# A change to a kernel

A Trainium2 kernel in raw Bass. Each change is traced through the code before it is run; then its result is given, and at the end why.

## The inputs

From the reference program:

~~~python
kernel_name = 'mk_adj_resnorm_d2_adj_r2_a75b9e'
~~~

The reference program's inputs, by name, type and shape:

~~~text
x: float32 [2048, 512]
adj: float32 [2048, 2048]
L0_gnn_W: float32 [8, 512, 64]
L0_gnn_a1: float32 [8, 64]
L0_gnn_a2: float32 [8, 64]
L0_gnn_W1: float32 [256, 512]
L0_gnn_b1: float32 [256]
L0_gnn_W2: float32 [128, 256]
L0_gnn_b2: float32 [128]
L0_gnn_W3: float32 [256, 128]
L0_gnn_b3: float32 [256]
L0_gnn_W4: float32 [512, 256]
L0_gnn_b4: float32 [512]
L1_gnn_rel_pair_index: int32 [10000, 2]
L1_gnn_Wq: float32 [512, 512]
L1_gnn_bq: float32 [512]
L1_gnn_Wk: float32 [512, 512]
L1_gnn_bk: float32 [512]
~~~

## The kernel

This version passes the check below. Parts that the changes do not touch are left out, as marked.

~~~python
import concourse.bass as bass
from concourse import mybir
from contextlib import ExitStack
F32 = mybir.dt.float32
BF16 = mybir.dt.bfloat16
I32 = mybir.dt.int32
ALU = mybir.AluOpType
ACT = mybir.ActivationFunctionType
AX = mybir.AxisListType
P = 128
N, F, H, DH = 2048, 512, 8, 64
NT = N // P
KT = F // P
BLK = 512
NB = N // BLK
TI = BLK // P
E1, E2, E3 = 256, 128, 256
EDGES = 10000
ET = 80
EP = EDGES // ET
TRASH = N * N
CH = 8
SPAN = 78.0
LOW = -44.0
EPS = 1e-5
DIAG = 1e-7
NP_BUF = 4
RING = 4
def build(nc, a):
    ds = bass.ds
    with ExitStack() as ctx:
        def sb(name, shape, dt=F32):
            return ctx.enter_context(nc.sbuf_tensor(name, shape, dt))
        def sem(name):
            return ctx.enter_context(nc.semaphore(name))
        def dram(name, shape, dt=F32):
            return nc.dram_tensor(name, shape, dt).ap()
        r_dram = dram("r_dram", (NB * H, BLK))
        f_dram = dram("f_dram", (ET, P))
# ... lines 40 to 44 left out
        adjT = sb("adjT", [P, NT, N], BF16)
        U = sb("U", [P, NT, H, DH])
        xs = U[:, :, :, :].rearrange("p j h d -> p j (h d)")
        WT = sb("WT", [P, 52, P])
        arena = sb("arena", [P, 15872])
        ED = sb("ED", [P, NT, H])
# ... lines 51 to 63 left out
        cst = sb("cst", [P, 4])
        adj_sum = sb("adj_sum", [P, NT])
        adj_diag = sb("adj_diag", [P, NT])
        pairs = sb("pairs", [P, 2 * ET], I32)
        eid = sb("eid", [P, ET], I32)
        sub_i = sb("sub_i", [P, ET], I32)
        obj_i = sb("obj_i", [P, ET], I32)
        fn_i = sb("fn_i", [P, ET], I32)
        tidx = sb("tidx", [P, ET], I32)
        didx = sb("didx", [P, ET], I32)
        t_got = sb("t_got", [P, ET], I32)
        ef = sb("ef", [P, 8, ET])
        sub_f, obj_f, fn_f, ft_f, trash_f, ok_f, live, adj_got = (ef[:, k, :] for k in range(8))
        stats = sb("stats", [P, NT, 6])
        var = sb("var", [P, NT, 2])
        rstd = sb("rstd", [P, NT])
        carrier = sb("carrier", [P, 1])
        adj_raw = [arena[:, 2048 * u:2048 * u + 2048] for u in range(2)]
        adj_b = [arena[:, 4096 + 1024 * u:5120 + 1024 * u].bitcast(BF16) for u in range(2)]
        x_in = [arena[:, 6144 + 512 * u:6656 + 512 * u] for u in range(2)]
        xT = [arena[:, 7168 + 512 * u:7680 + 512 * u] for u in range(2)]
        W_in = arena[:, 8704:10752].rearrange("p (k n) -> p k n", k=KT)
        a_in = [arena[:, 10752 + 512 * u:11264 + 512 * u] for u in range(2)]
        wa_tmp = arena[:, 11776:12288]
        s_row = arena[0:H, 8704:10752]
        d_row = arena[0:H, 10752:12800]
        d_lim = sb("d_lim", [H, 4])
        d_diag = sb("d_diag", [H, H])
        f_row = arena[0:ET, 12800:12928]
        pair_rows = adjT[:, 0:10, :].rearrange("p a n -> p (a n)").bitcast(F32)
        raw = U[:, :, :, :].rearrange("p j h d -> p (j h d)")
        w_raw = raw[:, 0:2560]
        W1r = w_raw[:, 0:1024].rearrange("p (o n) -> p o n", o=2)
        W2r = w_raw[:, 1024:1280]
        W3r = w_raw[:, 1280:1536].rearrange("p (o n) -> p o n", o=2)
        W4r = w_raw[:, 1536:2560].rearrange("p (o n) -> p o n", o=4)
        Wqr = arena[:, 12928:14976].rearrange("p (o n) -> p o n", o=4)
        Wkr = WT[:, 36:52, :].rearrange("p t n -> p (t n)").rearrange("p (o n) -> p o n", o=4)
        chunks = ([(W1r[:, o, k * P:(k + 1) * P]) for k in range(4) for o in range(2)]
# ... lines 103 to 149 left out
        Z = tab[:, 464:592]
# ... lines 151 to 160 left out
        A = [arena[:, 512 * u:512 * u + 512] for u in range(4)]
# ... lines 162 to 164 left out
        ps = ctx.enter_context(nc.psum_tensor("ps", [P, 8, 512], F32))
        psb = ps[:, :, :].rearrange("p b n -> p (b n)").bitcast(BF16).rearrange("p (b n) -> p b n", b=8)
        consts = sem("consts")
        pairs_in = sem("pairs_in")
        w_in = sem("w_in")
        wqk_in = sem("wqk_in")
        wqk_ps = sem("wqk_ps")
        wqk_sb = sem("wqk_sb")
        wh_in = sem("wh_in")
        small_in = sem("small_in")
        b4_in_s = sem("b4_in_s")
        bqk_in = sem("bqk_in")
        x_res_in = sem("x_res_in")
        dve_own = sem("dve_own")
        fn_ready = sem("fn_ready")
        fn_ps = sem("fn_ps")
        f_row_ready = sem("f_row_ready")
        f_out = sem("f_out")
        f_in = sem("f_in")
        idx_ready = sem("idx_ready")
        wa_ready = sem("wa_ready")
        wt_ps = sem("wt_ps")
        wt_sb = sem("wt_sb")
        x_in_s = [sem(f"x_in_s{u}") for u in range(2)]
        xT_ps = sem("xT_ps")
        xT_sb = sem("xT_sb")
        wh_ps = sem("wh_ps")
        wh_sb = sem("wh_sb")
        e_sb = sem("e_sb")
        rows_ps = sem("rows_ps")
        rows_sb = sem("rows_sb")
        d_ready = sem("d_ready")
        d_ps = sem("d_ps")
        shift_ready = sem("shift_ready")
        r_arg = sem("r_arg")
        r_ready = sem("r_ready")
        ed_ready = sem("ed_ready")
        u_ready = sem("u_ready")
        adj_in = [sem(f"adj_in{u}") for u in range(2)]
        adj_cast = sem("adj_cast")
        dve_loop = sem("dve_loop")
        adj_dg = sem("adj_dg")
        adj_ps = sem("adj_ps")
        adj_sb = sem("adj_sb")
        r_out = sem("r_out")
        r_in = [sem(f"r_in{u}") for u in range(2)]
        P_ready = sem("P_ready")
        P_free = sem("P_free")
        us_ready = sem("us_ready")
        bank_set = sem("bank_set")
        den_ready = sem("den_ready")
        rden_ready = sem("rden_ready")
        att_ev = sem("att_ev")
        b4_added = sem("b4_added")
        min_ready = sem("min_ready")
        exp_ready = sem("exp_ready")
        enc_ready = sem("enc_ready")
        z1_ps, z1_sb = sem("z1_ps"), sem("z1_sb")
        z2_ps, z2_sb = sem("z2_ps"), sem("z2_sb")
        z3_ps, z3_sb = sem("z3_ps"), sem("z3_sb")
# ... lines 225 to 231 left out
        x1_kept = sem("x1_kept")
        x1T_ps, x1T_sb = sem("x1T_ps"), sem("x1T_sb")
        qk_ps = sem("qk_ps")
        qk_sb = sem("qk_sb")
# ... lines 236 to 260 left out
        t9_ready = sem("t9_ready")
        w_ready = sem("w_ready")
        g9_ps = sem("g9_ps")
        v_sum = sem("v_sum")
        v_ready = sem("v_ready")
        d_out = sem("d_out")
        d_slot = [sem(f"d_slot{u}") for u in range(4)]
        A_tmp = sem("A_tmp")
        A_ready = sem("A_ready")
        A_free = sem("A_free")
        o_ev = sem("o_ev")
        o_st, o_var, o_ln, o_rstd, o_norm = sem("o_st"), sem("o_var"), sem("o_ln"), sem("o_rstd"), sem("o_norm")
        out_dma = [sem(f"out_dma{t}") for t in range(TI)]
        credits = ([(s, 2) for s in (wt_sb, xT_sb, wh_ps, wh_sb, e_sb, enc_ready, oh_used, obT_sb,
                                     mg_sb, v_ready)]
                   + [(adj_sb, 3), (adj_dg, 1), (att_ev, 1), (z1_sb, 4), (qk_sb, 2), (x1T_sb, 2), (x1_kept, 2), (P_free, NP_BUF), (A_ready, 4), (A_free, 4), (o_ev, 8)]
                   + [(s, 16) for s in qk_dma + out_dma])
        CHUNKS = ET // CH
        WB = 5
        block = ctx.enter_context(nc.Block())
        @block.sync
        def _(sp):
            sp.wait_ge(consts, 1)
            sp.dma_start(pairs[0:EP, :], a["pairs"].rearrange("(p t) c -> p (t c)", t=ET)).then_inc(pairs_in, 16)
            for k in range(KT):
                sp.dma_start(W_in[:, k, :].rearrange("p (h d) -> p h d", h=H),
                             a["W"][:, k * P:(k + 1) * P, :].rearrange("h p d -> p h d")).then_inc(wh_in, 16)
            for u, name in enumerate(("a1", "a2")):
                sp.dma_start(a_in[u], a[name].rearrange("h d -> (h d)").partition_broadcast(P)).then_inc(wh_in, 16)
            for u in range(2):
                sp.dma_start(x_in[u], a["x"][u * P:(u + 1) * P, :]).then_inc(x_in_s[u], 16)
            sp.dma_start(W1r, a["W1"].rearrange("(o p) n -> p o n", p=P)).then_inc(w_in, 16)
            sp.dma_start(W2r, a["W2"]).then_inc(w_in, 16)
            sp.dma_start(W3r, a["W3"].rearrange("(o p) n -> p o n", p=P)).then_inc(w_in, 16)
            sp.dma_start(W4r, a["W4"].rearrange("(o p) n -> p o n", p=P)).then_inc(w_in, 16)
            for c, name, n in ((0, "b1", 2), (2, "b2", 1), (3, "b3", 2)):
                for o in range(n):
                    sp.dma_start(bcol[:, c + o:c + o + 1],
                                 a[name][o * P:(o + 1) * P].unsqueeze(1)).then_inc(small_in, 16)
            sp.dma_start(b4_row[:, :], a["b4"].partition_broadcast(P)).then_inc(b4_in_s, 16)
            for w, name in enumerate(("bq", "bk")):
                sp.dma_start(bqk[:, w, :], a[name].partition_broadcast(P)).then_inc(bqk_in, 16)
            for u in range(2):
                sp.dma_start(adj_raw[u], a["adj"][u * P:(u + 1) * P, :]).then_inc(adj_in[u], 16)
            sp.wait_ge(f_row_ready, 1)
            sp.dma_start(f_dram, f_row).then_inc(f_out, 16)
            sp.wait_ge(f_out, 16)
            sp.dma_start(pair_rows, f_dram.rearrange("t e -> (t e)").partition_broadcast(P)).then_inc(f_in, 16)
            sp.dma_start(Wqr, a["Wq"].rearrange("(o p) n -> p o n", p=P)).then_inc(wqk_in, 16)
            sp.dma_start(Wkr, a["Wk"].rearrange("(o p) n -> p o n", p=P)).then_inc(wqk_in, 16)
            def load_x(i, u):
                sp.wait_ge(xT_ps, i + (u - 1))
                sp.dma_start(x_in[u], a["x"][ds((i + u) * P, P), :]).then_inc(x_in_s[u], 16)
            def load_adj(i, u):
                sp.wait_ge(adj_cast, i + (u - 1))
                sp.dma_start(adj_raw[u], a["adj"][ds((i + u) * P, P), :]).then_inc(adj_in[u], 16)
            with sp.Fori(1, NT // 4 + 1) as i_:
                for u in range(2):
                    load_x(i_ * 2, u)
            with sp.Fori(1, NT // 4) as i_:
                for u in range(2):
                    load_x(i_ * 2 + NT // 2, u)
                    load_adj(i_ * 2, u)
            with sp.Fori(NT // 4, NT // 2) as i_:
                for u in range(2):
                    load_adj(i_ * 2, u)
            sp.wait_ge(r_ready, 1)
            r_view = r_dram.rearrange("(g b u) n -> g u b n", b=NB, u=2)
            for h in range(H):
                sp.dma_start(r_view[h // 2, h % 2].unsqueeze(0),
                             s_row[h:h + 1, :].rearrange("p (b n) -> p b n", b=NB)).then_inc(r_out, 16)
            sp.wait_ge(r_out, 16 * H)
            for u in range(2):
                sp.dma_start(r_b[u], r_dram[u, :].partition_broadcast(P)).then_inc(r_in[u], 16)
            for k in range(4):
                sp.dma_start(d_dram[(60 + k) * P * BLK:(61 + k) * P * BLK, :].rearrange("(p m n) o -> p m (n o)", m=4, n=P),
                             zero[:, 0:P].unsqueeze(1).broadcast_to([P, 4, P])).then_inc(zeroed, 16)
            with sp.Fori(0, (NB * H - 2) // 2) as g_:
                g = g_ * 2
                for u in range(2):
                    sp.wait_ge(P_ready, (g + (u + 1)) * NT)
                    sp.dma_start(r_b[u], r_dram[ds(g + (u + 2), 1), :].rearrange("o n -> (o n)").partition_broadcast(P)
                                 ).then_inc(r_in[u], 16)
                for k in range(4):
# ... lines 345 to 348 left out
            with sp.Fori(0, NT) as t:
                for w, dst in enumerate((q_dram, k_dram)):
                    sp.wait_ge(qk_sb, t * 2 + (w + 3))
                    sp.dma_start(dst[ds(t * P, P), :], qk_out[w]).then_inc(qk_dma[w], 16)
            sp.wait_ge(c_row_ready, 1)
            sp.dma_start(c_dram, c_row).then_inc(c_out, 16)
            sp.wait_ge(c_out, 16)
            sp.dma_start(c_b, c_dram.rearrange("t p -> (t p)").partition_broadcast(P)).then_inc(c_in, 16)
            sp.wait_ge(d_out, 16 * ET)
            dj = d_dram[0:N * N, :].rearrange("(j i) o -> j (i o)", i=N)
            with sp.Fori(0, NB) as b:
                with sp.Fori(0, NT // 4) as jq:
                    for u in range(4):
                        sp.wait_ge(A_ready, b * NT + jq * 4 + (u + 1))
                        sp.dma_start(d_in[u], dj[ds((jq * 4 + u) * P, P), ds(b * BLK, BLK)]).then_inc(d_slot[u], 16)
            for w in range(2):
# ... lines 365 to 368 left out
        def _(pool):
# ... lines 370 to 386 left out
            for s, n in credits:
                pool.sem_inc(s, n)
            pool.wait_ge(idx_ready, 1)
            pool.wait_ge(consts, 13)
            for t in range(ET):
# ... lines 392 to 405 left out
            for w in range(2):
                pool.wait_ge(qk_dma[w], 16 * (NT + 1))
            pool.wait_ge(x1_kept, NT + 2)
            pool.wait_ge(sq_done, 2 * NT)
            for t in range(ET):
# ... lines 411 to 427 left out
        def _(pe):
# ... lines 429 to 441 left out
            def x_transposed(i):
                for u in range(2):
                    pe.wait_ge(x_in_s[u], i * 8 + 16)
                    pe.wait_ge(xT_sb, i + (u + 1))
                    for k in range(KT):
                        last = tr(ps[:, 2 + u, k * P:(k + 1) * P], x_in[u][:, k * P:(k + 1) * P], ident[:, :])
                    last.then_inc(xT_ps, 1)
            def x_products(i):
                for u in range(2):
                    pe.wait_ge(xT_sb, i + (u + 3))
                    pe.wait_ge(wh_sb, i + (u + 1))
                    pe.wait_ge(e_sb, i + (u + 1))
                    for k in range(KT):
                        mm(ps[:, 4 + u, :], xT[u][:, k * P:(k + 1) * P], W_in[:, k, :], start=(k == 0), stop=(k == KT - 1))
                    for k in range(KT):
                        last = mm(ps[:, 6 + u, 0:2 * H], xT[u][:, k * P:(k + 1) * P], Wa[:, k, :],
                                  start=(k == 0), stop=(k == KT - 1))
                    last.then_inc(wh_ps, 1)
            def adj_transposed(i, u):
                pe.wait_ge(adj_cast, i + (u + 1))
                for half in range(2):
                    pe.wait_ge(adj_sb, (i + u) * 2 + (half + 2))
                    for k in range(8):
                        j = half * 8 + k
                        last = tr(psb[:, half, k * P:(k + 1) * P], adj_b[u][:, j * P:(j + 1) * P], identb[:, :])
                    last.then_inc(adj_ps, 1)
            with pe.Fori(0, NT // 4) as i_:
                x_transposed(i_ * 2)
                x_products(i_ * 2)
            pe.wait_ge(wt_sb, 2 + WB)
            with pe.Fori(0, NT // 4) as i_:
                x_transposed(i_ * 2 + NT // 2)
                adj_transposed(i_ * 2, 0)
                x_products(i_ * 2 + NT // 2)
                adj_transposed(i_ * 2, 1)
            pe.wait_ge(e_sb, 2 + NT)
            pe.wait_ge(wh_sb, 2 + NT)
# ... lines 479 to 488 left out
            pe.wait_ge(rows_sb, 8)
            pe.wait_ge(wqk_in, 32)
            for first in (4 * WB + 16, 4 * WB):
                for k in range(16):
                    last = tr(ps[:, 2 + k // 4, (k % 4) * P:(k % 4 + 1) * P], chunks[first + k], ident[:, :])
                last.then_inc(wqk_ps, 1)
                with pe.Fori(*((NT // 4, 3 * NT // 8) if first > 4 * WB else (3 * NT // 8, NT // 2))) as i_:
                    for u in range(2):
                        adj_transposed(i_ * 2, u)
                pe.wait_ge(wqk_sb, 4 if first > 4 * WB else 8)
            for k in range(8):
                last = mm(ps[:, 2 + k // 4, (k % 4) * P:(k % 4 + 1) * P], ones[:, :], ones[:, :], start=True, stop=True)
            last.then_inc(bank_set, 1)
            with pe.Fori(0, H // 2) as hp:
                with pe.Fori(0, NB // 2) as b2:
                    for v in range(2):
                        m = hp * NB + b2 * 2 + v
                        pe.wait_ge(att_ev, m * 2 + 1)
                        for u in range(2):
                            pe.wait_ge(us_ready, hp * 4 + (2 * u + 2))
                            for j in range(NT):
                                pe.wait_ge(P_ready, m * (2 * NT) + (u * NT + j + 1))
                                mm(ps[:, 2 * v + u, :], Us[u][:, j, :], Pw[j % NP_BUF], start=(j == 0),
                                   stop=(j == NT - 1)).then_inc(P_free, 1)
            with pe.Fori(0, NB // 2) as b2:
                for v in range(2):
                    b = b2 * 2 + v
                    pe.wait_ge(enc_ready, b * 4 + 6)
                    for o in range(2):
                        pe.wait_ge(z1_sb, b * 2 + (o + 1))
                        for k in range(KT):
                            last = mm(ps[:, 4 + 2 * v + o, :], W1T[k][:, o * P:(o + 1) * P],
                                      encT[:, k, ds(b * BLK, BLK)], start=(k == 0), stop=(k == KT - 1))
                        last.then_inc(z1_ps, 1)
            for b in range(NB):
                pe.wait_ge(z1_sb, 4 + 2 * b + 2)
                for k in range(2):
                    last = mm(ps[:, b % 2, :], W2T[k], z1T[:, k, b * BLK:(b + 1) * BLK], start=(k == 0), stop=(k == 1))
                last.then_inc(z2_ps, 1)
                if b >= 1:
                    pe.wait_ge(z2_sb, b)
            pe.wait_ge(z1_sb, 4 + 2 * NB)
            for b in range(NB):
                pe.wait_ge(z2_sb, b + 1)
# ... lines 533 to 549 left out
            def x1_transposed(t, u):
                pe.wait_ge(x1_ready, t + 1)
                pe.wait_ge(x1T_sb, t + 1)
                for k in range(KT):
                    last = tr(ps[:, 2 + u, k * P:(k + 1) * P], y[u][:, k * P:(k + 1) * P], ident[:, :])
                last.then_inc(x1T_ps, 1)
            def q_and_k(t, u, more=True):
                pe.wait_ge(x1T_sb, t + 3)
                for w, wT in enumerate((WqT, WkT)):
                    pe.wait_ge(qk_sb, t * 2 + (w + 1))
                    for k in range(KT):
                        last = mm(ps[:, 4 + w, :], x1T[u][:, k * P:(k + 1) * P], wT[k],
                                  start=(k == 0), stop=(k == KT - 1))
                    last.then_inc(qk_ps, 1)
                    if w == 0 and more:
                        x1_transposed(t + 1, 1 - u)
# ... lines 566 to 611 left out
            with pe.Fori(0, (CHUNKS) // 2) as c_:
                c = c_ * 2
                for u in range(2):
# ... lines 615 to 620 left out
                    last.then_inc(g9_ps, 1)
            pe.wait_ge(x1_kept, NT + 2)
            pe.wait_ge(v_ready, 2 + CHUNKS)
            pe.wait_ge(c_row_ready, 1)
            with pe.Fori(0, (NB) // 2) as b_:
                b = b_ * 2
                for v in range(2):
                    pe.wait_ge(o_ev, (b + v) * 4 + 4)
                    for j in range(NT):
                        pe.wait_ge(A_ready, (b + v) * NT + (4 + j + 1))
                        for t in range(TI):
                            last = mm(ps[:, 4 * v + t, :], A[j % 4][:, t * P:(t + 1) * P], xs[:, j, :],
                                      start=(j == 0), stop=(j == NT - 1))
                        last.then_inc(A_free, 1)
        @block.scalar
        def _(act):
            fn = nc.scalar.activation
            act.wait_ge(fn_ps, 1)
            nc.scalar.copy(f_row, ps[0:ET, 7, 0:P]).then_inc(f_row_ready, 1)
            for g in range(WB):
                act.wait_ge(wt_ps, g + 1)
                nc.scalar.copy(WT[:, 4 * g:4 * g + 4, :].rearrange("p t n -> p (t n)"), ps[:, g % 2, :]).then_inc(wt_sb, 1)
            def x_copies(i):
                for u in range(2):
                    act.wait_ge(xT_ps, i + (u + 1))
                    act.wait_ge(wh_ps, i + (u + 1))
                    nc.scalar.copy(xT[u], ps[:, 2 + u, :]).then_inc(xT_sb, 1)
            def wh_copies(i):
                for u in range(2):
                    act.wait_ge(wh_ps, i + (u + 3))
                    nc.scalar.copy(U[:, ds(i + u, 1), :, :].rearrange("p o h d -> p (o h d)"),
                                   ps[:, 4 + u, :]).then_inc(wh_sb, 1)
                    nc.scalar.copy(e_col[:, ds(i + u, 1), :], ps[:, 6 + u, 0:2 * H]).then_inc(e_sb, 1)
            def adj_cast_and_sum(i, u):
                act.wait_ge(adj_in[u], i * 8 + 16)
                act.wait_ge(adj_sb, (i + u) * 2 + 1)
                fn(adj_b[u], adj_raw[u], ACT.Copy, accum_out=adj_sum[:, ds(i + u, 1)]).then_inc(adj_cast, 1)
            with act.Fori(0, NT // 4) as i_:
                x_copies(i_ * 2)
                wh_copies(i_ * 2)
            with act.Fori(0, NT // 4) as i_:
                x_copies(i_ * 2 + NT // 2)
                for u in range(2):
                    adj_cast_and_sum(i_ * 2, u)
                wh_copies(i_ * 2 + NT // 2)
            for g in range(4):
                act.wait_ge(rows_ps, g + 1)
                nc.scalar.copy(s_row[:, g * BLK:(g + 1) * BLK], ps[0:H, 2 + 2 * (g % 2), :]).then_inc(rows_sb, 1)
                nc.scalar.copy(d_row[:, g * BLK:(g + 1) * BLK], ps[0:H, 3 + 2 * (g % 2), :]).then_inc(rows_sb, 1)
            act.wait_ge(shift_ready, 1)
            fn(ED[:, :, :], e_col[:, :, H:2 * H], ACT.Exp).then_inc(ed_ready, 1)
            fn(q_col[:, :, :], e_col[:, :, H:2 * H], ACT.Exp, scale=-0.8).then_inc(ed_ready, 1)
            for step, tile in enumerate((36, 20)):
                act.wait_ge(wqk_ps, step + 1)
                for g in range(4):
                    nc.scalar.copy(WT[:, tile + 4 * g:tile + 4 * g + 4, :].rearrange("p t n -> p (t n)"),
                                   ps[:, 2 + g, :]).then_inc(wqk_sb, 1)
                if step == 1:
                    act.wait_ge(r_arg, 1)
                    fn(s_row, s_row, ACT.Exp, scale=0.8).then_inc(r_ready, 1)
                with act.Fori((2 + step) * NT // 8, (3 + step) * NT // 8) as i_:
                    for u in range(2):
                        adj_cast_and_sum(i_ * 2, u)
            act.wait_ge(u_ready, NT)
            act.wait_ge(r_out, 16 * H)
            def sources(hp, u):
                h = hp * 2 + u
                nc.scalar.copy(Us[u][:, :, u * DH:u * DH + DH], U[:, :, ds(h, 1), :].rearrange("p j o d -> p (j o) d")).then_inc(us_ready, 1)
                nc.scalar.copy(Us[u][:, :, (1 - u) * DH:(2 - u) * DH], ED[:, :, ds(h, 1)].broadcast_to([P, NT, DH])).then_inc(us_ready, 1)
            def denominators(m, v):
                act.wait_ge(P_free, m * (2 * NT) + NP_BUF)
                act.wait_ge(att_ev, m * 2 + 1)
                nc.scalar.copy(den[0:DH, :], ps[DH:P, 2 * (1 - v), :]).then_inc(den_ready, 1)
                nc.scalar.copy(den[DH:P, :], ps[0:DH, 2 * (1 - v) + 1, :]).then_inc(den_ready, 1)
            def pair_denominators(hp):
                with act.Fori(0, NB // 2) as b2:
                    for v in range(2):
                        denominators(hp * NB + b2 * 2 + v, v)
# ... lines 699 to 701 left out
            with act.Fori(0, H // 2 - 1) as hp:
                pair_denominators(hp)
                for u in range(2):
                    act.wait_ge(P_free, hp * (NB * 2 * NT) + ((NB * 2 - 1 + u) * NT + NP_BUF))
                    sources(hp + 1, u)
            pair_denominators(H // 2 - 1)
            def elu_exp(b):
                for k in range(KT):
                    act.wait_ge(min_ready, b * 4 + (k + 1))
                    fn(ebuf[:, k % 2, :], ebuf[:, k % 2, :], ACT.Exp).then_inc(exp_ready, 1)
            elu_exp(0)
            denominators(H // 2 * NB, 0)
# ... lines 714 to 716 left out
            with act.Fori(0, NB // 2) as b2:
                for v in range(2):
                    b = b2 * 2 + v
                    for o in range(2):
                        act.wait_ge(z1_ps, b * 2 + (o + 1))
                        fn(z1T[:, o, ds(b * BLK, BLK)], ps[:, 4 + 2 * v + o, :], ACT.Relu,
                           bias=bcol[:, o:o + 1]).then_inc(z1_sb, 1)
            for b in range(NB):
                act.wait_ge(z2_ps, b + 1)
                fn(z2T[:, b * BLK:(b + 1) * BLK], ps[:, b % 2, :], ACT.Relu, bias=bcol[:, 2:3]).then_inc(z2_sb, 1)
            for b in range(NB):
                for o in range(2):
# ... lines 729 to 731 left out
            act.wait_ge(var_ready, NT)
            fn(rstd[:, :], var[:, :, 1], ACT.Ln, bias=cst[:, 0:1]).then_inc(ln_ready, 1)
            act.wait_ge(ln_ready, 1)
            fn(rstd[:, :], rstd[:, :], ACT.Exp, scale=-0.5).then_inc(rstd_ready, 1)
            with act.Fori(0, NT // 2) as t2:
                for u in range(2):
                    t = t2 * 2 + u
                    act.wait_ge(x1T_ps, t + 1)
                    nc.scalar.copy(x1T[u], ps[:, 2 + u, :]).then_inc(x1T_sb, 1)
                    nc.scalar.copy(xs[:, ds(t, 1), :], y[u]).then_inc(x1_kept, 1)
            act.wait_ge(sq_ready, 1)
            fn(glob[0:1, 2:3], glob[0:1, 2:3], ACT.Ln).then_inc(g1_ready, 1)
            act.wait_ge(g_all, 1)
            fn(glob[:, 5:6], ps[:, 3, 0:1], ACT.Exp, scale=0.5).then_inc(bound_ready, 1)
            act.wait_ge(beta_ready, 1)
            with act.Fori(0, CHUNKS) as c:
# ... lines 748 to 753 left out
            act.wait_ge(lse_arg, 1)
            fn(base, base, ACT.Ln).then_inc(lse_ready, 1)
            act.wait_ge(m_ready, 1)
            fn(dterm, Z, ACT.Exp, scale=-1.0, bias=cst[:, 2:3]).then_inc(tabs_ready, 1)
            fn(base, Z, ACT.Exp, scale=-1.0).then_inc(tabs_ready, 1)
            act.wait_ge(p_arg, 1)
            fn(m_e, m_e, ACT.Exp).then_inc(p_exp, 1)
            act.wait_ge(c_ps, 1)
            nc.scalar.copy(c_row, ps[0:NT, 0, 0:P]).then_inc(c_row_ready, 1)
            with act.Fori(0, NB) as b:
                act.wait_ge(o_var, b * TI + TI)
                fn(rstd[:, 0:TI], var[:, 0:TI, 1], ACT.Ln, bias=cst[:, 0:1]).then_inc(o_ln, 1)
                act.wait_ge(o_ln, b + 1)
                fn(rstd[:, 0:TI], rstd[:, 0:TI], ACT.Exp, scale=-0.5).then_inc(o_rstd, 1)
                for t in range(TI):
                    act.wait_ge(o_norm, b * 4 + (t + 1))
                    act.dma_start(a["out"][ds((b * 4 + t) * P, P), :], o_buf[t]).then_inc(out_dma[t], 16)
        @block.vector
        def _(dve):
            v = nc.vector
            own = [0]
            def own_step(ins):
                own[0] += 1
                ins.then_inc(dve_own, 1)
                dve.wait_ge(dve_own, own[0])
# ... lines 779 to 788 left out
            own[0] += 1
            own_step(v.tensor_scalar(ft_f, obj_f, float(N), None, ALU.mult))
            own_step(v.tensor_tensor(ft_f, ft_f, sub_f, ALU.add))
            own_step(v.tensor_scalar(fn_f, sub_f, float(N), None, ALU.mult))
            v.tensor_tensor(fn_f, fn_f, obj_f, ALU.add).then_inc(fn_ready, 1)
            dve.wait_ge(fn_ready, 1)
            own_step(v.tensor_copy(fn_i[:, :], fn_f))
            own_step(v.tensor_scalar(trash_f, trash_f, float(TRASH), None, ALU.add))
            dve.wait_ge(wh_in, 16 * 6)
            for k in range(KT):
                for w in range(2):
                    own_step(v.tensor_tensor(wa_tmp, W_in[:, k, :], a_in[w], ALU.mult))
                    v.tensor_reduce(Wa[:, k, w * H:(w + 1) * H], wa_tmp.rearrange("p (h d) -> p h d", h=H),
                                    AX.X, ALU.add).then_inc(wa_ready, 1)
                    dve.wait_ge(wa_ready, 2 * k + w + 1)
            dve.wait_ge(f_in, 16)
            for t in range(ET):
                own_step(v.scalar_tensor_tensor(out=junk0, in0=pair_rows[:, t * P:(t + 1) * P],
                                                scalar=fn_f[:, t:t + 1], in1=tri, op0=ALU.is_equal, op1=ALU.mult,
                                                accum_out=live[:, t:t + 1]))
            own_step(v.tensor_scalar(live, live, 0.5, None, ALU.is_lt))
            own_step(v.tensor_tensor(ok_f, ok_f, live, ALU.mult))
            own_step(v.tensor_tensor(live, fn_f, trash_f, ALU.subtract))
            own_step(v.tensor_tensor(live, live, ok_f, ALU.mult))
            own_step(v.tensor_tensor(live, live, trash_f, ALU.add))
            v.tensor_copy(tidx[:, :], live).then_inc(idx_ready, 1)
            def adj_copies(i, u):
                dve.wait_ge(adj_cast, i + (u + 1))
                dve.wait_ge(adj_dg, i + (u + 1))
                v.scalar_tensor_tensor(out=junk0, in0=adj_b[u].rearrange("p (j n) -> p j n", n=P)[:, ds(i + u, 1), :]
                                       .rearrange("p o n -> p (o n)"), scalar=1.0, in1=identb[:, :], op0=ALU.mult,
                                       op1=ALU.mult, accum_out=adj_diag[:, ds(i + u, 1)]).then_inc(adj_dg, 1)
                for half in range(2):
                    dve.wait_ge(adj_ps, (i + u) * 2 + (half + 1))
                    v.tensor_copy(adjT[:, half * 8:half * 8 + 8, ds((i + u) * P, P)],
                                  psb[:, half, :].rearrange("p (j n) -> p j n", n=P)).then_inc(adj_sb, 1)
            with dve.Fori(0, NT // 4) as i_:
                for u in range(2):
                    adj_copies(i_ * 2, u)
            dve.wait_ge(rows_sb, 8)
            own_step(v.tensor_reduce(d_lim[:, 0:1], d_row, AX.X, ALU.max))
            own_step(v.tensor_reduce(d_lim[:, 1:2], d_row, AX.X, ALU.min))
            own_step(v.tensor_tensor(d_lim[:, 2:3], d_lim[:, 0:1], d_lim[:, 1:2], ALU.subtract))
            v.tensor_scalar(d_diag[:, :], ident[0:H, 0:H], d_lim[:, 0:1], None, ALU.mult).then_inc(d_ready, 1)
            dve.wait_ge(d_ps, 1)
            v.tensor_tensor(e_col[:, :, H:2 * H], e_col[:, :, H:2 * H],
                            ps[:, 6, 0:H].unsqueeze(1).broadcast_to([P, NT, H]), ALU.subtract).then_inc(shift_ready, 1)
            own_step(v.tensor_scalar(s_row, s_row, d_lim[:, 0:1], 0.0, ALU.add, ALU.max))
            v.tensor_scalar(s_row, s_row, d_lim[:, 2:3], None, ALU.min).then_inc(r_arg, 1)
            dve.wait_ge(ed_ready, 2)
            with dve.Fori(NT // 4, NT // 2) as i_:
# ... lines 840 to 848 left out
            dve.wait_ge(bank_set, 1)
            def divide(m, w, step):
                if step == 0:
                    dve.wait_ge(den_ready, m * 2 + 2)
                if step < 4:
                    part = slice(step * P, (step + 1) * P)
                    v.reciprocal(den[:, part], den[:, part]).then_inc(rden_ready, 1)
                else:
                    u = step - 4
                    rows = slice(u * DH, (u + 1) * DH)
                    dve.wait_ge(rden_ready, m * 4 + 4)
                    v.tensor_tensor(enc_all[rows, ds(m * BLK, BLK)], ps[rows, 2 * (1 - w) + u, :], den[rows, :],
                                     ALU.mult).then_inc(att_ev, 1)
            at_slot = {8: 0, 10: 1, 12: 2, 14: 3, 17: 4, 19: 5}
            with dve.Fori(0, H // 2) as hp:
                with dve.Fori(0, NB // 2) as b2:
                    for w in range(2):
                        b = b2 * 2 + w
                        m = hp * NB + b
                        for u in range(2):
                            dve.wait_ge(r_in[u], m * 16 + 16)
                            for j in range(NT):
                                if u * NT + j in at_slot:
                                    divide(m, w, at_slot[u * NT + j])
                                dve.wait_ge(P_free, m * (2 * NT) + (u * NT + j + 1))
                                v.scalar_tensor_tensor(out=Pw[j % NP_BUF], in0=r_b[u],
                                                        scalar=q_col[:, j, ds(hp * 2 + u, 1)],
                                                        in1=adjT[:, j, ds(b * BLK, BLK)], op0=ALU.max,
                                                        op1=ALU.mult).then_inc(P_ready, 1)
            def elu(b):
                for k in range(KT):
                    dve.wait_ge(enc_ready, b * 4 + (k + 1))
                    v.tensor_scalar(ebuf[:, k % 2, :], encT[:, k, ds(b * BLK, BLK)], 0.0, None, ALU.min).then_inc(min_ready, 1)
                    if k % 2:
                        for s in (k - 1, k):
                            dve.wait_ge(exp_ready, b * 4 + (s + 1))
                            v.scalar_tensor_tensor(out=encT[:, s, ds(b * BLK, BLK)], in0=ebuf[:, s % 2, :], scalar=-1.0,
                                                   in1=encT[:, s, ds(b * BLK, BLK)], op0=ALU.add,
                                                   op1=ALU.max).then_inc(enc_ready, 1)
            dve.wait_ge(att_ev, 2 * (H // 2 * NB) + 1)
            dve.wait_ge(P_ready, NB * H * NT)
            with dve.Fori(0, NB - 1) as b:
                elu(b)
            for step in range(6):
                divide(H // 2 * NB, 0, step)
            dve.wait_ge(att_ev, NB * H + 3)
            elu(NB - 1)
            dve.wait_ge(b4_in_s, 16)
# ... lines 897 to 908 left out
            def normalised(t, u):
                dve.wait_ge(x1_kept, t + 1)
                v.tensor_scalar(y[u], xs[:, ds(t, 1), :].rearrange("p o n -> p (o n)"),
                                var[:, ds(t, 1), 0:1].rearrange("p o n -> p (o n)"),
                                rstd[:, ds(t, 1)], ALU.subtract, ALU.mult).then_inc(x1_ready, 1)
            def q_and_k_biased(t):
                for w in range(2):
                    dve.wait_ge(qk_ps, t * 2 + (w + 1))
                    dve.wait_ge(qk_dma[w], t * 16 + 16)
                    v.tensor_tensor(qk_out[w], ps[:, 4 + w, :], bqk[:, w, :], ALU.add).then_inc(qk_sb, 1)
                    dve.wait_ge(qk_sb, t * 2 + (w + 3))
                    v.tensor_tensor(prod[w], qk_out[w], qk_out[w], ALU.mult).then_inc(sq_done, 1)
                    dve.wait_ge(sq_done, t * 2 + (w + 1))
                    v.tensor_reduce(norms[:, w, ds(t * H, H)], prod[w].rearrange("p (h d) -> p h d", h=H), AX.X,
                                    ALU.add).then_inc(norm_done, 1)
# ... lines 924 to 944 left out
            dve.wait_ge(aj_in, 16 * ET)
            dve.wait_ge(x1_kept, NT + 2)
            own_step(v.tensor_tensor(live, t_got[:, :], eid[:, :], ALU.is_equal))
            own_step(v.tensor_tensor(live, live, ok_f, ALU.mult))
# ... lines 949 to 962 left out
            def one_hot(c, u, vals, nh):
                one_hot_b(c, u)
                weighted(c, u, vals, nh).then_inc(oh_ready, 1)
            def one_hot_b(c, u):
                v.tensor_tensor(Ob[u], biota[:, :].unsqueeze(1).broadcast_to([P, CH, P]),
                                b_f[:, ds(c * CH, CH)].unsqueeze(2).broadcast_to([P, CH, P]),
                                ALU.is_equal).then_inc(oh_ready, 1)
            def weighted(c, u, vals, nh):
                return v.tensor_tensor(Wc[u][:, 0:CH * NT * nh].rearrange("p (t k h) -> p t k h", t=CH, k=NT),
                                       vals[:, ds(c * CH, CH), :].unsqueeze(2).broadcast_to([P, CH, NT, nh]),
                                       Oa[:, ds(c * CH, CH), :].unsqueeze(3).broadcast_to([P, CH, NT, nh]), ALU.mult)
# ... lines 974 to 1072 left out
            def aggregator(b, jq):
                for u in range(4):
                    n = b * NT + jq * 4 + u
                    dve.wait_ge(A_free, n + 1)
                    v.tensor_tensor(A[u], adjT[:, ds(jq * 4 + u, 1), ds(b * BLK, BLK)].rearrange("p o n -> p (o n)"),
                                    c_b[:, ds(b * BLK, BLK)], ALU.mult).then_inc(A_tmp, 1)
                    dve.wait_ge(A_tmp, n + 1)
                    dve.wait_ge(d_slot[u], b * 64 + jq * 16 + 16)
                    v.tensor_tensor(A[u], A[u], d_in[u], ALU.add).then_inc(A_ready, 1)
            def finish(b, w):
                for t in range(TI):
                    dve.wait_ge(A_free, b * NT + (NT + 4))
                    dve.wait_ge(out_dma[t], b * 16 + 16)
                    v.scalar_tensor_tensor(out=o_buf[t], in0=xs[:, ds(b * 4 + t, 1), :].rearrange("p o n -> p (o n)"),
                                           scalar=dcoef[:, ds(b * 4 + t, 1)], in1=ps[:, 4 * w + t, :],
                                           op0=ALU.mult, op1=ALU.add).then_inc(o_ev, 1)
                    dve.wait_ge(o_ev, b * 4 + (t + 9))
                    v.bn_stats(stats[:, t, :], o_buf[t]).then_inc(o_st, 1)
                dve.wait_ge(o_st, b * 4 + 4)
# ... lines 1092 to 1107 left out
_INS = {"x": "x", "adj": "adj", "W": "L0_gnn_W", "a1": "L0_gnn_a1", "a2": "L0_gnn_a2",
# ... lines 1109 to 1111 left out
def kernel(**inputs):
# ... lines 1113 to 1118 left out
    for short, name in _INS.items():
        arr = _np.ascontiguousarray(inputs[name])
        arrays[f"in_{short}"] = arr
        args[short] = nc.dram_tensor(f"in_{short}", arr.shape, _mybir.dt.from_np(arr.dtype), kind="ExternalInput").ap()
    args["out"] = nc.dram_tensor("out_0", (N, F), F32, kind="ExternalOutput").ap()
# ... lines 1124 to 1127 left out
~~~

## The check

Each version is built for the chip and then run in the instruction-level simulator with its race detector on. The run must end, and the outputs must be finite and agree with the reference within bounds. A version can fail by a data race, a semaphore race, a deadlock, NaN or inf, wrong values, a read of memory that it has not written, or a refusal by the build. The simulator fills memory that was never written with NaN and refuses most reads of bytes that still belong to an earlier tile. The race detector takes semaphore waits and drains, with what follows from them, as order. Queue order serves between TensorE's matmuls and transposes, except in the row-tile case below; on another engine it does not order a compute instruction's write after an earlier compute instruction's read, whatever the distance. It also counts as data races, when nothing orders them, two engines on one PSUM bank and 32-partition quadrant, reads included; two matmuls from different row tiles of one tiling mode into one bank and quadrant; and two Pool instructions in which different Q7 cores both read or both write the same 16 partitions, the cores being counted from each operand's start partition. A wait on an engine's compute instruction covers its earlier compute instructions. Most reads of SBUF or PSUM bytes last written under another tensor's name are refused, padding included.

## Change 1, to the kernel above

~~~diff
--- before.py
+++ after.py
@@ -78,7 +78,9 @@
         var = sb("var", [P, NT, 2])
         rstd = sb("rstd", [P, NT])
         carrier = sb("carrier", [P, 1])
-        adj_raw = [arena[:, 2048 * u:2048 * u + 2048] for u in range(2)]
+        adj_raw = [arena[:, w:w + 2048] for w in (0, 2048, 6144)]
+        def raw_buf(i):
+            return i % 2 if i < NT // 2 else (i - NT // 2) % 3
         adj_b = [arena[:, 4096 + 1024 * u:5120 + 1024 * u].bitcast(BF16) for u in range(2)]
         x_in = [arena[:, 6144 + 512 * u:6656 + 512 * u] for u in range(2)]
         xT = [arena[:, 7168 + 512 * u:7680 + 512 * u] for u in range(2)]
@@ -180,7 +182,7 @@
         fn_ps = sem("fn_ps")
         f_row_ready = sem("f_row_ready")
         f_out = sem("f_out")
-        f_in = sem("f_in")
+        f_in = [sem(f"f_in{q}") for q in range(4)]
         idx_ready = sem("idx_ready")
         wa_ready = sem("wa_ready")
         wt_ps = sem("wt_ps")
@@ -200,12 +202,13 @@
         r_ready = sem("r_ready")
         ed_ready = sem("ed_ready")
         u_ready = sem("u_ready")
-        adj_in = [sem(f"adj_in{u}") for u in range(2)]
+        adj_in = [sem(f"adj_in{u}") for u in range(3)]
         adj_cast = sem("adj_cast")
         dve_loop = sem("dve_loop")
         adj_dg = sem("adj_dg")
         adj_ps = sem("adj_ps")
-        adj_sb = sem("adj_sb")
+        adj_sb0 = sem("adj_sb0")
+        adj_sb1 = sem("adj_sb1")
         r_out = sem("r_out")
         r_in = [sem(f"r_in{u}") for u in range(2)]
         P_ready = sem("P_ready")
@@ -273,7 +276,7 @@
         out_dma = [sem(f"out_dma{t}") for t in range(TI)]
         credits = ([(s, 2) for s in (wt_sb, xT_sb, wh_ps, wh_sb, e_sb, enc_ready, oh_used, obT_sb,
                                      mg_sb, v_ready)]
-                   + [(adj_sb, 3), (adj_dg, 1), (att_ev, 1), (z1_sb, 4), (qk_sb, 2), (x1T_sb, 2), (x1_kept, 2), (P_free, NP_BUF), (A_ready, 4), (A_free, 4), (o_ev, 8)]
+                   + [(adj_sb0, 2), (adj_sb1, 1), (adj_dg, 1), (att_ev, 1), (z1_sb, 4), (qk_sb, 2), (x1T_sb, 2), (x1_kept, 2), (P_free, NP_BUF), (A_ready, 4), (A_free, 4), (o_ev, 8)]
                    + [(s, 16) for s in qk_dma + out_dma])
         CHUNKS = ET // CH
         WB = 5
@@ -305,25 +308,30 @@
             sp.wait_ge(f_row_ready, 1)
             sp.dma_start(f_dram, f_row).then_inc(f_out, 16)
             sp.wait_ge(f_out, 16)
-            sp.dma_start(pair_rows, f_dram.rearrange("t e -> (t e)").partition_broadcast(P)).then_inc(f_in, 16)
-            sp.dma_start(Wqr, a["Wq"].rearrange("(o p) n -> p o n", p=P)).then_inc(wqk_in, 16)
-            sp.dma_start(Wkr, a["Wk"].rearrange("(o p) n -> p o n", p=P)).then_inc(wqk_in, 16)
             def load_x(i, u):
                 sp.wait_ge(xT_ps, i + (u - 1))
                 sp.dma_start(x_in[u], a["x"][ds((i + u) * P, P), :]).then_inc(x_in_s[u], 16)
             def load_adj(i, u):
                 sp.wait_ge(adj_cast, i + (u - 1))
                 sp.dma_start(adj_raw[u], a["adj"][ds((i + u) * P, P), :]).then_inc(adj_in[u], 16)
-            with sp.Fori(1, NT // 4 + 1) as i_:
-                for u in range(2):
-                    load_x(i_ * 2, u)
+            for q in range(4):
+                part = slice(q * ET // 4 * P, (q + 1) * ET // 4 * P)
+                sp.dma_start(pair_rows[:, part], f_dram.rearrange("t e -> (t e)")[part].partition_broadcast(P)
+                             ).then_inc(f_in[q], 16)
+                for u in range(2):
+                    load_x(2 * q + 2, u)
+            sp.dma_start(Wqr, a["Wq"].rearrange("(o p) n -> p o n", p=P)).then_inc(wqk_in, 16)
+            sp.dma_start(Wkr, a["Wk"].rearrange("(o p) n -> p o n", p=P)).then_inc(wqk_in, 16)
             with sp.Fori(1, NT // 4) as i_:
                 for u in range(2):
                     load_x(i_ * 2 + NT // 2, u)
                     load_adj(i_ * 2, u)
-            with sp.Fori(NT // 4, NT // 2) as i_:
-                for u in range(2):
-                    load_adj(i_ * 2, u)
+            for i in range(NT // 2, NT):
+                if i == NT // 2 + 2:
+                    sp.wait_ge(wh_ps, 2 + NT)
+                else:
+                    sp.wait_ge(adj_cast, i - 1 if i < NT // 2 + 2 else i - 2)
+                sp.dma_start(adj_raw[raw_buf(i)], a["adj"][i * P:(i + 1) * P, :]).then_inc(adj_in[raw_buf(i)], 16)
             sp.wait_ge(r_ready, 1)
             r_view = r_dram.rearrange("(g b u) n -> g u b n", b=NB, u=2)
             for h in range(H):
@@ -460,7 +468,10 @@
             def adj_transposed(i, u):
                 pe.wait_ge(adj_cast, i + (u + 1))
                 for half in range(2):
-                    pe.wait_ge(adj_sb, (i + u) * 2 + (half + 2))
+                    if half == 0:
+                        pe.wait_ge(adj_sb0, i + (u + 2))
+                    else:
+                        pe.wait_ge(adj_sb1, i + (u + 1))
                     for k in range(8):
                         j = half * 8 + k
                         last = tr(psb[:, half, k * P:(k + 1) * P], adj_b[u][:, j * P:(j + 1) * P], identb[:, :])
@@ -653,16 +664,30 @@
                     nc.scalar.copy(e_col[:, ds(i + u, 1), :], ps[:, 6 + u, 0:2 * H]).then_inc(e_sb, 1)
             def adj_cast_and_sum(i, u):
                 act.wait_ge(adj_in[u], i * 8 + 16)
-                act.wait_ge(adj_sb, (i + u) * 2 + 1)
+                act.wait_ge(adj_sb0, i + (u + 1))
                 fn(adj_b[u], adj_raw[u], ACT.Copy, accum_out=adj_sum[:, ds(i + u, 1)]).then_inc(adj_cast, 1)
+            def adj_half(i, u):
+                act.wait_ge(adj_ps, (i + u) * 2 + 2)
+                nc.scalar.copy(adjT[:, 8:16, ds((i + u) * P, P)],
+                               psb[:, 1, :].rearrange("p (j n) -> p j n", n=P)).then_inc(adj_sb1, 1)
+            def adj_late(i):
+                turns = sum(raw_buf(k) == raw_buf(i) for k in range(i + 1))
+                act.wait_ge(adj_in[raw_buf(i)], 16 * turns)
+                act.wait_ge(adj_sb0, i + 1)
+                fn(adj_b[i % 2], adj_raw[raw_buf(i)], ACT.Copy, accum_out=adj_sum[:, i:i + 1]).then_inc(adj_cast, 1)
+                if i > NT // 2:
+                    adj_half(i - 1, 0)
             with act.Fori(0, NT // 4) as i_:
                 x_copies(i_ * 2)
                 wh_copies(i_ * 2)
+            act.wait_ge(idx_ready, 1)
             with act.Fori(0, NT // 4) as i_:
+                adj_cast_and_sum(i_ * 2, 0)
                 x_copies(i_ * 2 + NT // 2)
-                for u in range(2):
-                    adj_cast_and_sum(i_ * 2, u)
+                adj_cast_and_sum(i_ * 2, 1)
+                adj_half(i_ * 2, 0)
                 wh_copies(i_ * 2 + NT // 2)
+                adj_half(i_ * 2, 1)
             for g in range(4):
                 act.wait_ge(rows_ps, g + 1)
                 nc.scalar.copy(s_row[:, g * BLK:(g + 1) * BLK], ps[0:H, 2 + 2 * (g % 2), :]).then_inc(rows_sb, 1)
@@ -678,9 +703,9 @@
                 if step == 1:
                     act.wait_ge(r_arg, 1)
                     fn(s_row, s_row, ACT.Exp, scale=0.8).then_inc(r_ready, 1)
-                with act.Fori((2 + step) * NT // 8, (3 + step) * NT // 8) as i_:
-                    for u in range(2):
-                        adj_cast_and_sum(i_ * 2, u)
+                for i in range((2 + step) * NT // 4, (3 + step) * NT // 4):
+                    adj_late(i)
+            adj_half(NT - 1, 0)
             act.wait_ge(u_ready, NT)
             act.wait_ge(r_out, 16 * H)
             def sources(hp, u):
@@ -801,8 +826,9 @@
                     v.tensor_reduce(Wa[:, k, w * H:(w + 1) * H], wa_tmp.rearrange("p (h d) -> p h d", h=H),
                                     AX.X, ALU.add).then_inc(wa_ready, 1)
                     dve.wait_ge(wa_ready, 2 * k + w + 1)
-            dve.wait_ge(f_in, 16)
             for t in range(ET):
+                if t % (ET // 4) == 0:
+                    dve.wait_ge(f_in[t // (ET // 4)], 16)
                 own_step(v.scalar_tensor_tensor(out=junk0, in0=pair_rows[:, t * P:(t + 1) * P],
                                                 scalar=fn_f[:, t:t + 1], in1=tri, op0=ALU.is_equal, op1=ALU.mult,
                                                 accum_out=live[:, t:t + 1]))
@@ -818,10 +844,9 @@
                 v.scalar_tensor_tensor(out=junk0, in0=adj_b[u].rearrange("p (j n) -> p j n", n=P)[:, ds(i + u, 1), :]
                                        .rearrange("p o n -> p (o n)"), scalar=1.0, in1=identb[:, :], op0=ALU.mult,
                                        op1=ALU.mult, accum_out=adj_diag[:, ds(i + u, 1)]).then_inc(adj_dg, 1)
-                for half in range(2):
-                    dve.wait_ge(adj_ps, (i + u) * 2 + (half + 1))
-                    v.tensor_copy(adjT[:, half * 8:half * 8 + 8, ds((i + u) * P, P)],
-                                  psb[:, half, :].rearrange("p (j n) -> p j n", n=P)).then_inc(adj_sb, 1)
+                dve.wait_ge(adj_ps, (i + u) * 2 + 1)
+                v.tensor_copy(adjT[:, 0:8, ds((i + u) * P, P)],
+                              psb[:, 0, :].rearrange("p (j n) -> p j n", n=P)).then_inc(adj_sb0, 1)
             with dve.Fori(0, NT // 4) as i_:
                 for u in range(2):
                     adj_copies(i_ * 2, u)
~~~

### Trace

1. Hunks in order.
 - `adj_raw` gains a third view, arena 6144:8192; `raw_buf(i)` picks the slot.
 - `f_in` becomes four semaphores, `adj_in` three, and `adj_sb` splits into `adj_sb0` and `adj_sb1`. The credits become 2 and 1.
 - SP: the `pair_rows` load is cut into quarters among the x loads, `Wqr`/`Wkr` move later, and adj tiles 8..15 are unrolled.
 - PE: `adj_transposed` waits per half.
 - ACT: `adj_half` copies PSUM bank 1 into `adjT[:, 8:16]`, `adj_late` handles tiles 8..15, an `idx_ready` wait is added, and the loop body is reordered.
 - DVE: waits per quarter on `f_in`, and copies only half 0 (bank 0).

2. Third buffer. Arena 6144:8192 is exactly `x_in` (6144:7168) plus `xT` (7168:8192). Can the tile-10 load overwrite live x data? For i = 10 SP waits `wh_ps, 2 + NT` = 18. With credit 2 that is 16 products. PE transposes `x_in` and reads `xT` before those increments, having waited on `x_in_s` and `xT_sb`. All earlier accesses are therefore ordered, the ACT writes of `xT` included. It ends at 8192, short of `W_in` at 8704.

3. Slots for tiles 8..15 are 0,1,2,0,1,2,0,1.
 - Tile 8 waits `adj_cast` 7 (cast of tile 6, slot 0), and tile 9 waits 8 (tile 7, slot 1).
 - Tile 11 waits 9 (tile 8), 12 waits 10 (tile 9), 13 waits 11 (tile 10), 14 waits 12 (tile 11) and 15 waits 13 (tile 12).
 - Each names the previous user.
 - ACT turn counts: slot 0 has tiles 0,2,4,6, so tile 8 waits 80, 11 waits 96 and 14 waits 112. Tile 10 waits 16 on slot 2 and 13 waits 32.
 - Only one DMA per semaphore is in flight, because each load follows the cast that waited for the last. This meets the Trainium skill's DMA warning about shared semaphores.

4. Later users of 6144:8192. `r_b` loads can be issued once `adj_cast` is 13 and r is out, while the cast of tile 13 may still read slot 2. Is `r_b` there? Its definition, with those of `Us`, `Pw` and `enc_all`, is left out. `enc_all` needs 17 slots of 512 columns, 8704 in all, which suggests it covers arena 0:8704. Its writes follow `den_ready`, after all casts. The printed lines show no conflict, but this point stays unseen.

5. Quarters. `part` for q = 0 is columns 0:2560, and for q = 3 it is 7680:10240. DVE at t = 0, 20, 40, 60 waits `f_in[0..3]`, and t*128 falls in that quarter. The x loads in the loop are tiles 2,3 through 8,9, the same as `Fori(1, 5)`. Tile 9 needs `xT_ps` 8, which PE's first loop supplies. That loop needs `Wa`, which DVE makes before its first `f_in` wait, so there is no cycle. `Wqr` and `Wkr` are only read after `wqk_in` 32.

6. `adjT[:, 8:10]` belongs to `pair_rows`. Does ACT overwrite it too soon? `act.wait_ge(idx_ready, 1)` precedes every `adj_half`, and `idx_ready` is on the DVE copy after all 80 reads. It closes both the DVE reads and, through `f_in`, the DMA writes. DVE reaches `idx_ready` without needing an ACT cast, so the wait can be met.

7. First trip of the second ACT loop.
 - Cast 0: `adj_sb0` ≥ 1, credit 2. PE transposes x 8,9, then tile 0: `adj_sb0` ≥ 2 and `adj_sb1` ≥ 1, both by credit, so `adj_ps` is 2.
 - ACT copies x, casts tile 1 (`adj_sb0` ≥ 2), and `adj_half(0,0)` waits `adj_ps` 2, making `adj_sb1` 2.
 - PE does the products. ACT's `wh_copies` follows. PE tile 1: `adj_sb0` ≥ 3 needs DVE's tile 0, and `adj_sb1` ≥ 2 is there. `adj_half(0,1)` waits 4.
 - Trip 1: cast 2 needs `adj_in[0]` 32. SP issues it after `xT_ps` 9 and `adj_cast` 1, both met.
 - Last trip: `adj_half(6,1)` waits `adj_ps` 16. PE tile 7 needs `adj_sb0` 9, i.e. DVE tile 6, in DVE's first loop. No deadlock.

8. Is `adj_b` protected from a cast overwriting data PE's half 1 still reads? `adj_sb0` ≥ i+1 means i-1 real copies, tiles up to i-2, which covers half 0 and the earlier DVE diagonal read. Half 1 is covered by ACT's own `adj_half(i-2)` wait on `adj_ps`: `adj_late(10)` follows `adj_half(8)` inside `adj_late(9)`, while tiles 8 and 9 follow `adj_half(6)` and `adj_half(7)` from the loop. Tile 15 follows `adj_half(13)` in `adj_late(14)`.

9. Late phase. PE transposes 8..11 between the two chunk groups. PE tile 11 needs `adj_cast` 12, `adj_sb0` 13 (DVE tile 10) and `adj_sb1` 12 (halves 0..10). `adj_half(10)` is inside `adj_late(11)`, so the order works. Tile 11's half is copied in `adj_late(12)`, after `wqk_ps` 2, which PE can issue without it. `r_arg` comes from DVE before its `ed_ready` wait. DVE lines around 840 to 848 are left out.

10. PSUM. Bank 0 is read by DVE, bank 1 by ACT. PE rewrites bank 0 for tile n after n real `adj_sb0` copies and bank 1 after n real `adj_sb1` copies. The late phase's chunk transposes use banks 2..5 and the ones products banks 2 and 3. Attention writes bank 1 only after `us_ready` 4; `sources` follow `adj_half(15)` on ACT, so that wait covers the read. Bank 0 is covered by `P_ready`, which follows DVE's copy.

11. DVE now reads `adjT` rows written by ACT with no direct wait. `bank_set` follows PE's `adj_sb1` ≥ 16, i.e. halves 0..14. Tile 15 is not covered there. Its columns 1920:2048 belong to block 3, first read at m = 3 after `P_free` values beyond the four credits. Those come from PE matmuls issued after `us_ready`, hence after ACT's `adj_half(15)`. Ordered.

12. Legality. `adj_half` reads bf16 PSUM at aligned starts and writes SBUF in shape [128, 8, 128]; ACT may read PSUM in any dtype. Integer arguments to `ds` already occur in `divide`. Five more semaphores are added. Credits reach each split semaphore before DVE or ACT can add to it.

13. Weighing: no fault follows from the printed lines. The riskiest new access is the tile-10 load over `x_in`/`xT`, closed by `sp.wait_ge(wh_ps, 2 + NT)`. The next is DVE's read of ACT-written `adjT` tile 15, closed through `us_ready` and `P_free`. What remains is the unseen placement of `r_b` and its neighbours. The forecast is a pass.

Verdict before the run: it passes the check (chance of passing: 82 in 100).

### Result

The version passed the check.

## Why change 1 passed

A near version failed with a semaphore race:

~~~text
SemaphoreRace: DVE (I-4344) waits for semaphore $116 f_in >= 16, which can be met by SP (I-79) (incremented it to 16) and also by SP (I-84) (incremented it to 32): on hardware the wait may pass after either.
~~~

From that version to this one:

~~~diff
--- before.py
+++ after.py
@@ -183,5 +183,5 @@
         f_row_ready = sem("f_row_ready")
         f_out = sem("f_out")
-        f_in = sem("f_in")
+        f_in = [sem(f"f_in{q}") for q in range(4)]
         idx_ready = sem("idx_ready")
         wa_ready = sem("wa_ready")
@@ -318,5 +318,5 @@
                 part = slice(q * ET // 4 * P, (q + 1) * ET // 4 * P)
                 sp.dma_start(pair_rows[:, part], f_dram.rearrange("t e -> (t e)")[part].partition_broadcast(P)
-                             ).then_inc(f_in, 16)
+                             ).then_inc(f_in[q], 16)
                 for u in range(2):
                     load_x(2 * q + 2, u)
@@ -681,4 +681,5 @@
                 x_copies(i_ * 2)
                 wh_copies(i_ * 2)
+            act.wait_ge(idx_ready, 1)
             with act.Fori(0, NT // 4) as i_:
                 adj_cast_and_sum(i_ * 2, 0)
@@ -828,5 +829,5 @@
             for t in range(ET):
                 if t % (ET // 4) == 0:
-                    dve.wait_ge(f_in, 16 * (t // (ET // 4) + 1))
+                    dve.wait_ge(f_in[t // (ET // 4)], 16)
                 own_step(v.scalar_tensor_tensor(out=junk0, in0=pair_rows[:, t * P:(t + 1) * P],
                                                 scalar=fn_f[:, t:t + 1], in1=tri, op0=ALU.is_equal, op1=ALU.mult,
~~~

The easiest break is the split of `pair_rows` into four loads. SP issues the load of quarter q+1 after `load_x`, which waits only on `xT_ps`; nothing printed there waits for quarter q to land. Several quarters can therefore be in flight together.

`f_in = [sem(f"f_in{q}") for q in range(4)]`, `.then_inc(f_in[q], 16)` and `dve.wait_ge(f_in[t // (ET // 4)], 16)` give each quarter its own semaphore. DVE at t = 0, 20, 40 and 60 can pass only on the quarter it is about to read.

The near version put all four on one `f_in` and waited for 16, 32, 48 and 64. It also lacked `act.wait_ge(idx_ready, 1)`, the wait that step 6 relies on; the message does not concern that line. Its message says the wait for 16 can be met by I-79, which takes it to 16, and also by I-84, which takes it to 32. Counting the printed SP instructions, these are likely the loads of quarters 0 and 1.

The Trainium skill's DMA page gives the rule: with two DMAs in flight on one semaphore, the later one's early engine increments can fill the count before the earlier data has all landed. It advises one semaphore per in-flight slot. On a chip DVE could then read stale `pair_rows`; not run there. The kernel before the change had one load on `f_in`.

The trace in hindsight. The forecast was right. Step 5 matters most: it maps t = 0, 20, 40, 60 to `f_in[0..3]` and to columns 0:2560 through 7680:10240. It does not say why four semaphores are needed. Step 3 cites the shared-semaphore rule, but only for `adj_in`, and step 13 ranks the tile-10 load as riskiest instead of these quarters.

Step 4 guesses from left-out definitions of `r_b` and `enc_all`. Steps 10 and 11 lean on the first `sources` calls, which are also left out. The pass settles these doubts for the simulator's check only.

To carry over. When one DMA is split into parts that are awaited one at a time, check that parts in flight together do not share a semaphore: rising thresholds on one count do not say which part has landed.
